# A change to a kernel

A Trainium2 kernel in raw Bass. Each change is traced through the code before it is run; then its result is given, and at the end why.

## The inputs

From the reference program:

~~~python
kernel_name = 'mk_flamingo_gated_d1_seqx_r4_2de49d'
~~~

The reference program's inputs, by name, type and shape:

~~~text
x: float32 [2, 1024, 256]
ctx_768: float32 [2, 64, 192]
mask_1x1xSxS2_bk0: bool [1, 1, 1024, 64]
g_xattn: float32 [1]
g_ffn: float32 [1]
L0_xattn_ln_gamma: float32 [256]
L0_xattn_ln_beta: float32 [256]
L0_xattn_Wq: float32 [256, 1024]
L0_xattn_Wkv: float32 [192, 2048]
L0_xattn_Wo: float32 [1024, 256]
L0_xattn_bo: float32 [256]
L0_ffn_gate_w: float32 [16, 256]
L0_ffn_w1: float32 [16, 256, 512]
L0_ffn_w2: float32 [16, 512, 256]
~~~

## The kernel

This version passes the check below. Parts that the changes do not touch are left out, as marked.

~~~python
from contextlib import ExitStack
import concourse.bass as bass
from concourse import mybir
F32 = mybir.dt.float32
F32R = mybir.dt.float32r
BF16 = mybir.dt.bfloat16
F16 = mybir.dt.float16
U32 = mybir.dt.uint32
I32 = mybir.dt.int32
U8 = mybir.dt.uint8
ALU = mybir.AluOpType
ACT = mybir.ActivationFunctionType
AX = mybir.AxisListType
P = 128
BATCH, SEQ, DIM = 2, 1024, 256
TOKENS = BATCH * SEQ
TILES = TOKENS // P
LAST = TILES - 1
PER_BATCH = SEQ // P
DC = DIM // P
KEYS, CTX = 64, 192
HEADS, HDIM = 16, 64
INNER = HEADS * HDIM
HC = INNER // P
HK = HEADS * KEYS
HALF = HK // 2
EXPERTS, FF = 16, 512
FC = FF // P
CAPACITY = int(1.25 * TOKENS * 2 / EXPERTS)
SLOT_TILES = -(-CAPACITY // P)
SLOTS = [min(P, CAPACITY - P * j) for j in range(SLOT_TILES)]
ROW = DIM + 2
TOKEN, WEIGHT = DIM, DIM + 1
RING = 6
GATHERS = 5
DUMMY = SLOT_TILES * P
EPS = 1e-5
MASKED = 1e30
SCALE = HDIM ** -0.5
class Count:
    def __init__(self, engine, sem):
        self.engine, self.sem, self.k = engine, sem, 0
    def done(self, instruction):
        self.k += 1
        instruction.then_inc(self.sem, 1)
        self.engine.wait_ge(self.sem, self.k)
    def mark(self, instruction):
        self.k += 1
        instruction.then_inc(self.sem, 1)
    def sync(self):
        wait(self.engine, self.sem, self.k)
def exists(t, n=TILES):
    return 0 <= t < n
def wait(engine, sem, value):
    if value > 0:
        engine.wait_ge(sem, value)
def build(nc, x, ctx_in, mask, g_xattn, g_ffn, ln_gamma, ln_beta, wq, wkv, wo, bo, gate_w, w1, w2, out):
    padded = nc.dram_tensor("padded", [EXPERTS * TOKENS, ROW], F32, kind="Internal").ap()
# ... lines 59 to 64 left out
    with ExitStack() as held:
        def sb(name, shape, dt=F32):
            return held.enter_context(nc.sbuf_tensor(name, shape, dt))
        def pb(name, shape, dt=F32):
            return held.enter_context(nc.psum_tensor(name, shape, dt))
        def sem(name):
            return held.enter_context(nc.semaphore(name))
# ... lines 72 to 88 left out
        before = sb("before", [P, P], BF16)
# ... lines 90 to 153 left out
        slot_row = sb("slot_row", [P, 2, 2, 2], U32)
        w2_third = sb("w2_third", [P, 2 * FC, DIM], F32R)
        y_low = sb("y_low", [P - SLOTS[2], DIM])
        raw1 = sb("raw1", [P, 2, DC, FF])
        raw2 = wo_sb[:, :, :].rearrange("p (a c) d -> p a c d", a=2)
        xg = diag[:, 0:GATHERS * SLOT_TILES * ROW].rearrange("p (r k w) -> p r k w", r=GATHERS, k=SLOT_TILES)
        empty = sb("empty", [P, SLOT_TILES, ROW])
        h_first = wkv_a[:, 0:FC * CAPACITY].rearrange("p (c s) -> p c s", c=FC)
        y = wqT[:, 0:2 * SLOT_TILES].rearrange("p (a t) d -> p a t d", a=2)
        def w1_hl(p, k):
            return score_t[:, (4 * p + k) * 1024:(4 * p + k + 1) * 1024].rearrange("p (c f) -> p c f", c=DC)
        def w2_hl(p, k):
            if p == 2:
                return w2_third[:, FC * k:FC * (k + 1)]
            return score_t[:, (4 * p + 2 + k) * 1024:(4 * p + 3 + k) * 1024].rearrange("p (c d) -> p c d", c=FC)
        def h_both(p):
            n = 2 * FC * CAPACITY
            return value_t[:, p * n:(p + 1) * n].rearrange("p (c s) -> p c s", c=FC)
        def h_high_of(p):
            return h_both(p)[:, :, 0:CAPACITY]
        def h_low_of(p):
            return h_both(p)[:, :, CAPACITY + SLOTS[2]:]
        def h_third(p):
            return h_both(p)[:, :, 2 * P:2 * P + 2 * SLOTS[2]]
        def x_hl(p, k):
            n, at = DC * CAPACITY, 4 * FC * CAPACITY
            return value_t[:, at + (2 * p + k) * n:at + (2 * p + k + 1) * n].rearrange("p (c s) -> p c s", c=DC)
        ps_scores = pb("ps_scores", [P, 4, 512])
        ps_pT = pb("ps_pT", [P, 2, 512])
        ps_out = pb("ps_out", [P, 512])
        ps_misc = pb("ps_misc", [P, 512])
        ps_x1T = ps_scores[:, 3, 0:DIM]
        ps_zT = ps_misc[:, 0:DIM]
        def attn_of(t):
            return ps_misc[:, 0:DIM] if t == LAST else ps_out[:, 0:DIM]
        def pT_of(t, k):
            return pT_last[:, k] if t == LAST else pT[:, k]
        ps_logits = ps_scores[:, 2, 0:32].rearrange("p (a e) -> p a e", a=2)
        def count_bank(r):
            bank = ps_scores[:, 0, 0:32] if r >= LATE_PAIR else ps_scores[:, 2, 32:64]
            return bank.rearrange("p (a e) -> p a e", a=2)
        def h_at(t, h):
            if t == 0:
                return h_first[:, 2 * h:2 * h + 2]
            return ps_scores[:, 2 * h:2 * h + 2, 0:CAPACITY]
        def near_end(e):
            return e >= EXPERTS - 2
        def y_bank(e, k):
            n = SLOTS[k]
            if k == 2:
                return ps_misc[0:n, 0:DIM]
            if near_end(e):
                return ps_pT[0:n, k, 0:DIM] if e == EXPERTS - 2 else ps_scores[0:n, k, 0:DIM]
            return ps_out[0:n, k * DIM:(k + 1) * DIM]
        ld_ctx, ld_wv, ld_wo = (sem(f"ld_{n}") for n in ("ctx", "wv", "wo"))
        ld_wk = [sem(f"ld_wk{n}") for n in range(2)]
        ld_wq = [sem(f"ld_wq{n}") for n in range(2)]
        ld_x = [sem(f"ld_x{n}") for n in range(3)]
        ld_gate, ld_small, ld_mask = (sem(f"ld_{n}") for n in ("gate", "small", "mask"))
        consts, diag0, idle_ready = sem("consts"), sem("diag0"), sem("idle_ready")
        gate_centred, rows_sent = sem("gate_centred"), sem("rows_sent")
        filled, out_act, out_dve = sem("filled"), sem("out_act"), sem("out_dve")
        gates_ready, mask_ready = sem("gates_ready"), sem("mask_ready")
        stats1_ready, ln1_ready = sem("stats1_ready"), sem("ln1_ready")
        z1_ready, z1_turned, xn_ready, xn_split = sem("z1_ready"), sem("z1_turned"), sem("xn_ready"), sem("xn_split")
        scored, centred, low_ready, exped0, exped1 = (sem(n) for n in ("scored", "centred", "low_ready", "exped0", "exped1"))
        norm_ready, normed = sem("norm_ready"), sem("normed")
        turned, p_high, p_low, attended = sem("turned"), sem("p_high"), sem("p_low"), sem("attended")
        x1_ready, stats2_ready, ln2_ready = (sem(n) for n in ("x1_ready", "stats2_ready", "ln2_ready"))
        z2_ready, x1_turned, x1T_ready, logits, gated = (sem(n) for n in ("z2_ready", "x1_turned", "x1T_ready", "logits", "gated"))
        gated_read, shifted = sem("gated_read"), sem("shifted")
        x1_stored = [sem(f"x1_stored{k}") for k in range(2)]
        chosen_ready, counted, counts_read, slots_ready = (sem(n) for n in ("chosen_ready", "counted", "counts_read", "slots_ready"))
        spare_stored, empty_ready, empty_stored = sem("spare_stored"), sem("empty_ready"), sem("empty_stored")
        dispatched = [sem(f"dispatched{k}") for k in range(2)]
        dve_done, routing_done, pool_done = sem("dve_done"), sem("routing_done"), sem("pool_done")
        w1_loaded = [sem(f"w1_loaded{k}") for k in range(2)]
        w2_loaded = [sem(f"w2_loaded{k}") for k in range(2)]
        w1_high, w1_low, w2_high, w2_low = (sem(n) for n in ("w1_high", "w1_low", "w2_high", "w2_low"))
        fetched = [sem(f"fetched{k}") for k in range(GATHERS)]
        tailed = [sem(f"tailed{k}") for k in range(GATHERS)]
        added = [sem(f"added{k}") for k in range(2)]
        xg_turned, x_high, x_low = sem("xg_turned"), sem("x_high"), sem("x_low")
        h_made, h_act, h_high, h_low = sem("h_made"), sem("h_act"), sem("h_high"), sem("h_low")
        y_made, y_ready, y_lowered, y_last = sem("y_made"), sem("y_ready"), sem("y_lowered"), sem("y_last")
        JOBS = [("ctx", 0)] + [("kr", n) for n in range(2)]
        JOBS += [("kt", 0), ("gate", 0), ("kt", 1)] + [("q", n) for n in range(HC // 2)]
        JOBS += [("score", n) for n in range(4)] + [("vr", n) for n in range(2)]
        N_FIRST = len(JOBS)
        JOBS += [("score", n) for n in range(4, 6)] + [("vt", n) for n in range(2)] + [("score", n) for n in range(6, HC)]
        N_KEYS = len(JOBS)
        JOBS += [("value", n) for n in range(HC)]
        N_JOBS = len(JOBS)
        JOB_OF = {job: n for n, job in enumerate(JOBS)}
        BANKS = [ps_scores[:, n] for n in range(4)], [ps_pT[:, 0], ps_pT[:, 1], ps_out[:, :], ps_scores[:, 3]]
        JOBS_AFTER = {-2: range(N_FIRST, N_FIRST + 4), -1: range(N_FIRST + 4, N_KEYS + 4), 0: range(N_KEYS + 4, N_JOBS)}
        X_FIRST = 2
        NORMS = ((0, X_FIRST), (X_FIRST, TILES // 2), (TILES // 2, TILES - 4), (TILES - 4, TILES))
        def bank_of(n):
            return BANKS[0][n % 4] if n < N_KEYS else BANKS[1][(n - N_KEYS) % 4]
        SPLIT_W2 = {-2: (0, 1), -1: ()}
        PAIRS = TILES // 2
        LATE_PAIR = PAIRS - 3
        LATE_TILE = 2 * LATE_PAIR + 2
        CONSTS = 7
        block = held.enter_context(nc.Block())
        def steps(step, job=None, jobs_after=None, end=TILES):
            jobs_after = jobs_after or JOBS_AFTER
            for s in range(-2, end):
                step(s, s % 2, s // 2)
                if job:
                    for n in jobs_after.get(s, ()):
                        job(n, *JOBS[n])
        def dispatch_done(engine, r):
            engine.wait_ge(dispatched[r % 2], 64 * (r // 2 + 1))
        def expert_steps(step):
            for e in range(-4, EXPERTS):
                step(e, e % 2, e // 2)
        @block.sync
        def _(sp):
# ... lines 274 to 292 left out
            sp.dma_start(out[TOKENS:TOKENS + DUMMY, :].rearrange("(j p) d -> p j d", p=P),
                         zeros[:, None, :].to_broadcast([P, SLOT_TILES, DIM])).then_inc(spare_stored, 16)
            for e in range(2):
                sp.dma_start(raw1[:, e], w1_load[e]).then_inc(w1_loaded[e], 16)
# ... lines 297 to 301 left out
            def step(s, j, i):
                if s == 2:
                    sp.wait_ge(filled, N_JOBS)
                    for e in range(2):
                        sp.dma_start(raw2[:, e], w2_load[e]).then_inc(w2_loaded[e], 16)
                t, p = s - 3, (j + 1) % 2
                if exists(t):
                    sp.wait_ge(x1_ready, t + 1)
                    sp.dma_start(out[t * P:(t + 1) * P, :], x1[:, p]).then_inc(x1_stored[p], 16)
# ... lines 311 to 313 left out
            def fetch(e):
                if exists(e, EXPERTS):
                    n = e - GATHERS
                    if n >= 0:
                        sp.wait_ge(added[n % 2], SLOT_TILES * 16 * (n // 2 + 1))
                    at, r = e * TOKENS, e % GATHERS
                    sp.dma_start(xg[:, r, 0:2], padded[at:at + 2 * P, :].rearrange("(k p) r -> p k r", p=P)
                                 ).then_inc(fetched[r], 16)
                    if e > 0:
                        sp.dma_start(xg[0:SLOTS[2], r, 2], padded[at + 2 * P:at + CAPACITY, :]).then_inc(fetched[r], 16)
                    sp.dma_start(xg[SLOTS[2]:, r, 2, TOKEN:], padded[at + 2 * P:at + CAPACITY, TOKEN:]).then_inc(tailed[r], 16)
            for e in range(2):
                fetch(e)
            def expert(e, j, i):
                n = e + 3
                if 2 <= n < EXPERTS:
                    sp.wait_ge(w2_low, n - 1)
                    sp.dma_start(raw2[:, n % 2], w2_load[n]).then_inc(w2_loaded[n % 2], 16)
                n = e + 4
                if 2 <= n < EXPERTS:
                    sp.wait_ge(w1_low, n - 1)
                    sp.dma_start(raw1[:, n % 2], w1_load[n]).then_inc(w1_loaded[n % 2], 16)
                if e >= -1:
                    fetch(e + 3)
            expert_steps(expert)
        @block.gpsimd
        def _(pool):
# ... lines 341 to 366 left out
            def first_norms(a, b):
# ... lines 368 to 377 left out
                done.done(pool.tensor_tensor(la, ln_r[:, a:b], mean, ALU.mult))
                pool.tensor_scalar(ln_nb[:, a:b], la, -1.0, None, ALU.mult).then_inc(ln1_ready, 1)
            first_norms(0, X_FIRST)
            def mark_tokens(r):
                if r >= RING // 2:
                    dispatch_done(pool, r - RING // 2)
                at = 2 * r % RING
                done.done(pool.tensor_tensor(z2[:, at:at + 2, :, TOKEN].bitcast(I32), token[:, 2 * r:2 * r + 2, None].to_broadcast([P, 2, 2]),
                                             zeros[:, 0:4].bitcast(I32).rearrange("p (k q) -> p k q", k=2), ALU.add))
            def dispatch(r, k, choices=(0, 1)):
                pool.wait_ge(z2_ready, 2 * r + k + 1)
                for q in choices:
                    pool.indirect_dma_start(padded, bass.IndirectOffsetOnAxis(ap=slot_row[:, r % 2, k, q:q + 1], axis=0),
                                            z2[:, (2 * r + k) % RING, q], None).then_inc(dispatched[r % 2], 16)
            def second_norm(t):
                p = t % 2
                pool.wait_ge(stats2_ready, t + 1)
                if t >= LATE_TILE:
                    pool.tensor_tensor(l2[:, p, 1:2], l2[:, p, 0:1], power[:, 0:1], ALU.pow).then_inc(ln2_ready, 1)
                    return
                wait(pool, z2_ready, t - 1)
                done.done(pool.tensor_tensor(l2[:, p, 0:1], mv2[:, p, 1:2], eps_c[:, :], ALU.add))
                done.done(pool.tensor_tensor(l2[:, p, 1:2], l2[:, p, 0:1], power[:, 0:1], ALU.pow))
                pool.tensor_scalar(l2[:, p, 2:3], mv2[:, p, 0:1], l2[:, p, 1:2], -1.0, ALU.mult, ALU.mult).then_inc(ln2_ready, 1)
            def step(s, j, i):
                if s == 0:
                    first_norms(*NORMS[1])
                def split():
                    t, p = s + 1, (j + 1) % 2
                    if exists(t):
                        pool.wait_ge(xn_ready, t + 1)
                        wait(pool, scored, 2 * (t - 1))
                        done.done(pool.tensor_copy(xn[:, p, 0], xn_full[:, :, :]))
                        pool.tensor_tensor(xn[:, p, 1], xn_full[:, :, :], xn[:, p, 0].bitcast(F32),
                                           ALU.subtract).then_inc(xn_split, 1)
                def normalise():
                    t, p = s - 1, (j + 1) % 2
                    if exists(t):
                        pool.wait_ge(norm_ready, t + 1)
                        pool.tensor_tensor(probs[:, p], probs[:, p], norm[:, p, :, None].to_broadcast([P, HEADS, KEYS]),
                                           ALU.mult).then_inc(normed, 1)
                if 1 <= s <= 2:
                    normalise()
# ... lines 421 to 432 left out
                r = i - 3
                if exists(r, PAIRS) and s < LAST:
                    if j == 0:
                        mark_tokens(r)
# ... lines 437 to 439 left out
                        if r == 0:
                            pool.wait_ge(empty_stored, 16 * SLOT_TILES)
                    dispatch(r, j)
                    if s == LAST - 1:
# ... lines 444 to 450 left out
            pool.tensor_tensor(probs[:, p], probs[:, p], norm[:, p, :, None].to_broadcast([P, HEADS, KEYS]),
                               ALU.mult).then_inc(normed, 1)
            dispatch(PAIRS - 3, 1)
            mark_tokens(PAIRS - 2)
            mark_tokens(PAIRS - 1)
            pool.wait_ge(slots_ready, PAIRS - 1)
            dispatch(PAIRS - 2, 0, (0,))
            second_norm(LAST - 1)
            dispatch(PAIRS - 2, 0, (1,))
            dispatch(PAIRS - 2, 1, (0,))
            second_norm(LAST)
            dispatch(PAIRS - 2, 1, (1,))
            for k in range(2):
                pool.wait_ge(slots_ready, PAIRS + k)
                dispatch(PAIRS - 1, k)
            pool.memset(sent[:, :], 0.0).then_inc(rows_sent, 1)
            for k in range(2):
                pool.wait_ge(x1_stored[k], 16 * TILES // 2)
            pool.wait_ge(spare_stored, 16)
            for e in range(EXPERTS):
                j, i, r = e % 2, e // 2, e % GATHERS
                pool.wait_ge(fetched[r], 32 * (e // GATHERS + 1))
                pool.wait_ge(tailed[r], 16 * (e // GATHERS + 1))
                wait(pool, added[(j + 1) % 2], SLOT_TILES * 16 * (i + j))
                for k in range(SLOT_TILES):
                    if k == SLOT_TILES - 1:
                        pool.wait_ge(y_last, e + 1)
                    elif near_end(e) or k == 0:
                        pool.wait_ge(y_ready, 2 * e + k + 1 if near_end(e) else 2 * e + 2)
                    pool.indirect_dma_start(out, bass.IndirectOffsetOnAxis(ap=xg[0:SLOTS[k], r, k, TOKEN:TOKEN + 1].bitcast(U32), axis=0),
                                            y[0:SLOTS[k], j, k], None, compute_op=ALU.add).then_inc(added[j], 16)
            for k in range(2):
                pool.wait_ge(added[k], SLOT_TILES * 16 * EXPERTS // 2)
        @block.scalar
        def _(act):
            act.dma_start(gate_in[0:EXPERTS, :], gate_w).then_inc(ld_gate, 16)
            act.dma_start(gate_in[EXPERTS:EXPERTS + DC, 0:P], ln_gamma.rearrange("(c p) -> c p", p=P)).then_inc(ld_gate, 16)
            act.dma_start(gate_in[EXPERTS + DC:, 0:P], ln_beta.rearrange("(c p) -> c p", p=P)).then_inc(ld_gate, 16)
            def job(n, kind, a):
                act.wait_ge(filled, n + 1)
                bank = bank_of(n)
                if kind == "ctx":
                    op = act.activation(ctxT[:, 0], bank[:, 0:P], ACT.Copy)
                elif kind == "gate":
                    op = act.activation(small_t[:, 0:EXPERTS], bank[:, 0:EXPERTS], ACT.Copy)
                elif kind in ("kr", "vr"):
                    at = a * INNER // 2
                    op = act.activation(kv_rows[0:HDIM, 0 if kind == "kr" else 1, at:at + INNER // 2], bank[0:HDIM], ACT.Copy)
                elif kind in ("kt", "vt"):
                    if JOB_OF[("vt", 0)] == n:
                        act.wait_ge(ld_small, 16 * 3)
                        act.activation(tgates[:, :], gates[:, :], ACT.Tanh).then_inc(gates_ready, 1)
                    act.wait_ge(diag0, 1 if kind == "kt" else 2)
                    to = (k_diag if kind == "kt" else v_diag)[0:HDIM, 4 * a:4 * a + 4, :, 0:KEYS]
                    op = act.activation(to, bank[0:HDIM].rearrange("p (c b m) -> p c b m", c=4, b=BATCH), ACT.Copy,
                                        scale=-SCALE if kind == "kt" else 1.0)
                elif kind == "q":
                    op = act.activation(wqT[0:HDIM, 2 * a:2 * a + 2].rearrange("p c d -> p (c d)"), bank[0:HDIM], ACT.Copy)
                elif kind == "score":
                    c, q = a // (HC // 2), a % (HC // 2)
                    for b in range(BATCH):
                        op = act.activation(score_w[0][:, c, b, 2 * q * P:(2 * q + 2) * P].rearrange("p (c k) -> p c k", c=2),
                                            bank.rearrange("p (c b k) -> p c b k", c=2, b=BATCH)[:, :, b], ACT.Copy)
                else:
                    b, q = a // (HC // 2), a % (HC // 2)
                    op = act.activation(value_w[0][:, b, 2 * q:2 * q + 2].rearrange("p c d -> p (c d)"), bank, ACT.Copy)
                op.then_inc(out_act, 1)
            for n in range(N_FIRST):
                job(n, *JOBS[n])
            def copy_probs(t, halves=(0, 1)):
                for h in halves:
                    act.wait_ge(turned, 2 * t + h + 1)
                    if t == LAST:
                        act.wait_ge(scored, 2 * TILES)
                    elif h == 0:
                        wait(act, attended, t)
                    act.activation(pT_of(t, 0)[:, 4 * h:4 * h + 4].rearrange("p c n -> p (c n)"), ps_pT[:, h],
                                   ACT.Copy).then_inc(p_high, 1)
            def second_rows(t):
                p = t % 2
                act.wait_ge(ln2_ready, t + 1)
                bias = l2[:, p, 2:3]
                if t >= LATE_TILE:
                    bias = shift[:, p]
                    act.activation(bias, l2[:, p, 2:3], ACT.Copy, scale=l2[:, p, 1:2]).then_inc(shifted, 1)
                    act.wait_ge(shifted, t - LATE_TILE + 1)
                if t >= RING:
                    dispatch_done(act, (t - RING) // 2)
                act.activation(z2[:, t % RING, :, 0:DIM], x1[:, p, None, :].to_broadcast([P, 2, DIM]), ACT.Identity,
                               bias=bias, scale=l2[:, p, 1:2]).then_inc(z2_ready, 1)
            def copy_x1(t):
                act.wait_ge(x1_turned, t + 1)
                wait(act, logits, t)
                act.activation(x1T[:, :, :].rearrange("p c n -> p (c n)"), ps_x1T, ACT.Copy).then_inc(x1T_ready, 1)
            def gate_exp(t):
                p = t % 2
                act.wait_ge(ln2_ready, t + 1)
                act.wait_ge(logits, t + 1)
                wait(act, gated_read, t - 1)
                act.activation(gexp[:, p], ps_logits[:, p], ACT.Exp, scale=l2[:, p, 1:2]).then_inc(gated, 1)
            def probs_exp(t):
                j = t % 2
                act.wait_ge(centred, t + 1)
                act.activation(probs[:, j, 0:8], probs[:, j, 0:8], ACT.Exp, scale=-1.0).then_inc(exped0, 1)
                act.wait_ge(low_ready, t + 1)
                for n in range(8, HEADS):
                    at = (n - 8) * KEYS
                    op = act.activation(probs[:, j, n], ps_scores[:, 1, at:at + KEYS], ACT.Exp, scale=-1.0,
                                        bias=row_low[:, n:n + 1], accum_out=row_sum[:, j, n:n + 1])
                op.then_inc(exped1, 1)
            def step(s, j, i):
# ... lines 562 to 574 left out
                if exists(t):
# ... lines 576 to 579 left out
                    act.activation(z1[:, :], x_all[:, t], ACT.Identity,
                                   bias=ln_nb[:, t:t + 1], scale=ln_r[:, t:t + 1]).then_inc(z1_ready, 1)
                if exists(s - 3):
                    copy_x1(s - 3)
                if exists(s - 3) and s < LAST:
                    gate_exp(s - 3)
                if exists(s):
# ... lines 587 to 605 left out
            def rows_high(t, j):
                if exists(t, EXPERTS):
                    act.wait_ge(xg_turned, t + 1)
                    act.activation(x_hl(j, 0), ps_pT[:, :, 0:CAPACITY], ACT.Copy).then_inc(x_high, 1)
            def expert(e, j, i):
                if e == -1:
                    for k in range(2):
                        act.wait_ge(dispatched[k], 64 * PAIRS // 2)
                    act.dma_start(xg[0:SLOTS[2], 0, 2], padded[2 * P:CAPACITY, :]).then_inc(fetched[0], 16)
                    for t in range(2):
                        rows_high(t, t)
                t = e + 1
                if exists(t, EXPERTS):
                    for h in range(2):
                        act.wait_ge(h_made, 2 * t + h + 1)
                        act.activation(h_at(t, h), ps_scores[:, 2 * h:2 * h + 2, 0:CAPACITY], ACT.Gelu).then_inc(h_act, 1)
                if e >= 0:
                    rows_high(e + 2, j)
                t, p = e + 3, (j + 1) % 2
                if exists(t, EXPERTS):
                    act.wait_ge(w1_loaded[p], 16 * (t // 2 + 1))
                    wait(act, h_made, 2 * (t - 1))
                    if t < 2:
                        act.wait_ge(scored, 2 * TILES)
                    act.activation(w1_hl(p, 0), raw1[:, p], ACT.Copy).then_inc(w1_high, 1)
                for t in SPLIT_W2.get(e, (e + 2,)):
                    if exists(t, EXPERTS):
                        wait(act, y_made, SLOT_TILES * (t - 2))
                        act.wait_ge(w2_loaded[t % 2], 16 * (t // 2 + 1))
                        act.activation(w2_hl(t % 3, 0), raw2[:, t % 2], ACT.Copy).then_inc(w2_high, 1)
                if exists(e, EXPERTS):
                    wait(act, added[j], SLOT_TILES * 16 * i)
                    act.wait_ge(fetched[e % GATHERS], 32 * (e // GATHERS + 1))
                    act.wait_ge(tailed[e % GATHERS], 16 * (e // GATHERS + 1))
                    for k in range(SLOT_TILES):
                        act.wait_ge(y_made, SLOT_TILES * e + (2 if k == 0 and not near_end(e) else k + 1))
                        if k == SLOT_TILES - 1:
                            wait(act, y_last, e)
                            act.activation(y_low[:, :], ps_misc[SLOTS[k]:, 0:DIM], ACT.Copy,
                                           scale=xg[SLOTS[k]:, e % GATHERS, k, WEIGHT:WEIGHT + 1]).then_inc(y_lowered, 1)
                        else:
                            act.activation(y[0:SLOTS[k], j, k], y_bank(e, k), ACT.Copy,
                                           scale=xg[0:SLOTS[k], e % GATHERS, k, WEIGHT:WEIGHT + 1]).then_inc(y_ready, 1)
            expert_steps(expert)
        @block.vector
        def _(dve):
            done = Count(dve, dve_done)
            def job(n, kind, a):
                dve.wait_ge(filled, n + 1)
                bank = bank_of(n)
                if kind == "ctx":
                    dve.wait_ge(out_act, 1)
                    op = dve.tensor_copy(ctxT[0:CTX - P, 1], bank[0:CTX - P, P:2 * P])
                elif kind == "gate":
                    dve.wait_ge(out_act, n + 1)
                    op = dve.tensor_copy(small_t[:, EXPERTS:], bank[:, EXPERTS:DC * EXPERTS + 2 * DC])
                elif kind in ("kr", "vr"):
                    at = a * INNER // 2
                    op = dve.tensor_copy(kv_rows[HDIM:P, 0 if kind == "kr" else 1, at:at + INNER // 2], bank[HDIM:P])
                elif kind in ("kt", "vt"):
                    dve.wait_ge(diag0, 1 if kind == "kt" else 2)
                    to = (k_diag if kind == "kt" else v_diag)[HDIM:P, 4 * a:4 * a + 4, :, KEYS:P]
                    op = dve.tensor_scalar(to, bank[HDIM:P].rearrange("p (c b m) -> p c b m", c=4, b=BATCH),
                                           -SCALE if kind == "kt" else 1.0, None, ALU.mult)
                elif kind == "q":
                    op = dve.tensor_copy(wqT[HDIM:P, 2 * a:2 * a + 2].rearrange("p c d -> p (c d)"), bank[HDIM:P])
                elif kind == "score":
                    dve.wait_ge(out_act, n + 1)
                    c, q = a // (HC // 2), a % (HC // 2)
                    for b in range(BATCH):
                        hi, lo = (score_w[k][:, c, b, 2 * q * P:(2 * q + 2) * P].rearrange("p (c k) -> p c k", c=2) for k in range(2))
                        op = dve.tensor_tensor(lo, bank.rearrange("p (c b k) -> p c b k", c=2, b=BATCH)[:, :, b],
                                               hi.bitcast(F32), ALU.subtract)
                else:
                    dve.wait_ge(out_act, n + 1)
                    b, q = a // (HC // 2), a % (HC // 2)
# ... lines 682 to 684 left out
            def stats(a, b):
                for m in range(a, b):
                    done.mark(dve.bn_stats(stats1[:, m], x_all[:, m]))
                done.sync()
                for m in range(a, b):
                    dve.bn_aggr(mv1[:, m], stats1[:, m]).then_inc(stats1_ready, 1)
            def seen_keys():
                dve.wait_ge(ld_mask, 16)
                done.done(dve.tensor_scalar(mask_b[:, :, :], mask8[:, :, :], -1.0, -MASKED, ALU.add, ALU.mult))
                done.done(dve.tensor_reduce(seen[:, :], mask8[:, :, :], AX.X, ALU.max))
                done.done(dve.reciprocal(seen_r[:, :], seen[:, :]))
                dve.tensor_scalar(nan_row[:, :], seen_r[:, :], 0.0, None, ALU.mult).then_inc(mask_ready, 1)
            dve.memset(zeros[:, :], 0.0).then_inc(idle_ready, 1)
            job(0, *JOBS[0])
            dve.wait_ge(ld_gate, 48)
            done.done(dve.tensor_reduce(gate_mean[:, 0:1], gate_in[0:EXPERTS, :], AX.X, ALU.add))
            done.done(dve.tensor_scalar(gate_mean[:, 1:2], gate_mean[:, 0:1], 1.0 / DIM, None, ALU.mult))
            dve.tensor_scalar(gate_in[0:EXPERTS, :], gate_in[0:EXPERTS, :], gate_mean[:, 1:2], -1.0, ALU.subtract, ALU.mult
# ... lines 703 to 717 left out
            def counts_of(r):
                dve.wait_ge(counted, r + 1)
                for k in range(2):
                    op = dve.tensor_tensor(rsel[:, k], chosen[:, k],
                                           count_bank(r)[:, k, None, :].to_broadcast([P, 2, EXPERTS]), ALU.mult)
                op.then_inc(counts_read, 1)
            def second_stats(t):
                p = t % 2
                done.sync()
                dve.wait_ge(z2_ready, t - 1)
                done.done(dve.bn_aggr(mv2[:, p], stats2[:, :]))
                dve.tensor_scalar(l2[:, p, 2:3], mv2[:, p, 0:1], -1.0, None, ALU.mult)
                dve.tensor_scalar(l2[:, p, 0:1], mv2[:, p, 1:2], EPS, None, ALU.add).then_inc(stats2_ready, 1)
            def step(s, j, i):
                r = i - 2 if j == 1 else i - 3
# ... lines 733 to 735 left out
                def low(h):
                    if exists(s - 2):
                        dve.wait_ge(p_high, 2 * (s - 2) + h + 1)
                        dve.tensor_tensor(pT[:, 1, 4 * h:4 * h + 4].rearrange("p c n -> p (c n)"), ps_pT[:, h],
                                          pT[:, 0, 4 * h:4 * h + 4].rearrange("p c n -> p (c n)").bitcast(F32),
                                          ALU.subtract).then_inc(p_low, 1)
# ... lines 742 to 794 left out
                if exists(t1):
                    nan = nan_row[:, t1 % PER_BATCH:t1 % PER_BATCH + 1]
                    done.sync()
                    wait(dve, normed, t1 - 1)
                    dve.tensor_scalar(norm[:, p1], row_inv[:, :], nan, None, ALU.add).then_inc(norm_ready, 1)
                if s == 1:
                    for n in JOBS_AFTER[0]:
# ... lines 802 to 849 left out
            def low_probs(t, h):
                dve.wait_ge(p_high, 2 * t + h + 1)
                dve.tensor_tensor(pT_of(t, 1)[:, 4 * h:4 * h + 4].rearrange("p c n -> p (c n)"), ps_pT[:, h],
                                  pT_of(t, 0)[:, 4 * h:4 * h + 4].rearrange("p c n -> p (c n)").bitcast(F32),
                                  ALU.subtract).then_inc(p_low, 1)
            def first_residual(t):
                p = t % 2
                dve.wait_ge(attended, t + 1)
                dve.wait_ge(x1_stored[p], 16 * (t // 2))
                dve.wait_ge(z2_ready, t - 1)
                dve.scalar_tensor_tensor(x1[:, p], attn_of(t), tgates[:, 0:1], x_all[:, t], ALU.mult, ALU.add).then_inc(x1_ready, 1)
                dve.wait_ge(x1_ready, t + 1)
                done.mark(dve.bn_stats(stats2[:, :], x1[:, p]))
            def begin(r, a, b):
                dve.wait_ge(gated, 2 * r + b)
                link.done(dve.tensor_scalar(gden[:, a:b, :], gexp[:, a:b, :], 1.0, None, ALU.add))
                link.done(dve.reciprocal(prob0[:, a:b, :], gden[:, a:b, :]))
                dve.tensor_scalar(prob[:, a:b, :], prob0[:, a:b, :], -1.0, None, ALU.max).then_inc(gated_read, b - a)
                dve.wait_ge(gated_read, 2 * r + b)
                for k in range(a, b):
                    link.mark(dve.max(top[:, k], prob[:, k]))
            def find(a, b):
                link.sync()
                for k in range(a, b):
                    link.mark(dve.max_index(top_i[:, k], top[:, k], prob[:, k]))
            def choose(r, a, b):
                n = b - a
                link.done(dve.tensor_tensor(chosen[:, a:b, :, :], iota_f[:, None, None, :].to_broadcast([P, n, 2, EXPERTS]),
                                            top_i[:, a:b, 0:2, None].to_broadcast([P, n, 2, EXPERTS]), ALU.is_equal))
                with nc.allow_low_precision(reason="counts of 0, 1 and 2 are exact"):
                    dve.tensor_reduce(both[:, a:b, :], chosen[:, a:b, :, :].rearrange("p k q e -> p k e q"), AX.X, ALU.add
                                      ).then_inc(chosen_ready, 1)
                link.done(dve.scalar_tensor_tensor(den[:, a:b, :], top[:, a:b, 0:1], 1e-6, top[:, a:b, 1:2], ALU.add, ALU.add))
                link.done(dve.reciprocal(rden[:, a:b, :], den[:, a:b, :]))
                at = 2 * r % RING
                link.mark(dve.scalar_tensor_tensor(z2[:, at + a:at + b, :, WEIGHT], top[:, a:b, 0:2], tgates[:, 1:2],
                                                   rden[:, a:b, :].to_broadcast([P, n, 2]), ALU.mult, ALU.mult))
            def place(r, a, b, n):
                dve.wait_ge(counts_read, n)
                link.done(dve.tensor_reduce(rank[:, a:b, :], rsel[:, a:b, :, :], AX.X, ALU.add))
                dispatch_done(dve, r - 2)
                dve.scalar_tensor_tensor(slot_row[:, r % 2, a:b], top_i[:, a:b, 0:2], float(TOKENS), rank[:, a:b, :], ALU.mult, ALU.add
                                         ).then_inc(slots_ready, 1)
                for k in range(a, b):
                    link.done(dve.tensor_tensor(running[:, :], running[:, :], both[:, k], ALU.add))
            def counts_of_one(k):
                dve.wait_ge(counted, PAIRS + k)
                dve.tensor_tensor(rsel[:, k], chosen[:, k], count_bank(PAIRS - 1)[:, k, None, :].to_broadcast([P, 2, EXPERTS]), ALU.mult
                                  ).then_inc(counts_read, 1)
# ... lines 899 to 907 left out
            dve.wait_ge(normed, t - 1)
            dve.tensor_scalar(norm[:, p], row_inv[:, :], nan, None, ALU.add).then_inc(norm_ready, 1)
            low_probs(LAST - 1, 0)
            low_probs(LAST - 1, 1)
# ... lines 912 to 935 left out
            def rows_low(t, j):
                if exists(t, EXPERTS):
                    dve.wait_ge(x_high, t + 1)
                    dve.tensor_tensor(x_hl(j, 1), ps_pT[:, :, 0:CAPACITY], x_hl(j, 0).bitcast(F32), ALU.subtract).then_inc(x_low, 1)
            def expert(e, j, i):
                if e == -1:
# ... lines 942 to 944 left out
                if exists(t, EXPERTS):
                    for h in range(2):
                        fs, n = slice(2 * h, 2 * h + 2), 2 * P
                        dve.wait_ge(h_act, 2 * t + h + 1)
                        wait(dve, y_made, SLOT_TILES * (t - 1))
                        dve.tensor_copy(h_high_of(p)[:, fs], h_at(t, h)).then_inc(h_high, 1)
                        dve.wait_ge(h_high, 2 * t + h + 1)
                        dve.tensor_tensor(h_low_of(p)[:, fs], h_at(t, h)[:, :, 0:n], h_high_of(p)[:, fs, 0:n].bitcast(F32), ALU.subtract)
                        dve.tensor_tensor(h_third(p)[:, fs, SLOTS[2]:], h_at(t, h)[:, :, n:], h_high_of(p)[:, fs, n:].bitcast(F32),
                                          ALU.subtract).then_inc(h_low, 1)
                if e >= 0:
                    rows_low(e + 2, j)
                t, p = e + 3, (j + 1) % 2
                if exists(t, EXPERTS):
                    if t == 0:
                        dve.wait_ge(rows_sent, 1)
                    dve.wait_ge(w1_high, t + 1)
                    dve.tensor_tensor(w1_hl(p, 1), raw1[:, p], w1_hl(p, 0).bitcast(F32), ALU.subtract).then_inc(w1_low, 1)
                for t in SPLIT_W2.get(e, (e + 2,)):
                    if exists(t, EXPERTS):
                        dve.wait_ge(w2_high, t + 1)
                        dve.tensor_tensor(w2_hl(t % 3, 1), raw2[:, t % 2], w2_hl(t % 3, 0).bitcast(F32), ALU.subtract
                                          ).then_inc(w2_low, 1)
                if exists(e, EXPERTS):
                    n = SLOTS[2]
                    wait(dve, added[j], SLOT_TILES * 16 * i)
                    dve.wait_ge(fetched[e % GATHERS], 32 * (e // GATHERS + 1))
                    dve.wait_ge(tailed[e % GATHERS], 16 * (e // GATHERS + 1))
                    dve.wait_ge(y_lowered, e + 1)
                    dve.scalar_tensor_tensor(y[0:n, j, 2], y_bank(e, 2), xg[0:n, e % GATHERS, 2, WEIGHT:WEIGHT + 1], y_low[:, :], ALU.mult, ALU.add
                                             ).then_inc(y_last, 1)
            expert_steps(expert)
        @block.tensor
        def _(pe):
            def job(n, kind, a):
                bank = bank_of(n)
                wait(pe, out_act, n - 3)
                wait(pe, out_dve, n - 3)
                if kind == "ctx":
                    pe.wait_ge(consts, 1)
                    pe.wait_ge(ld_ctx, 16)
                    pe.transpose(bank[:, 0:P], ctx_sb[:, 0:P], ident[:, :])
                    op = pe.transpose(bank[0:CTX - P, P:2 * P], ctx_sb[:, P:CTX], ident[:, :])
                elif kind == "gate":
                    pe.wait_ge(gate_centred, 1)
                    rows = EXPERTS + 2 * DC
                    pe.transpose(bank[:, 0:rows], gate_in[:, 0:P], ident[0:rows, 0:rows])
                    op = pe.transpose(bank[:, rows:rows + EXPERTS], gate_in[0:EXPERTS, P:2 * P],
                                      ident[0:EXPERTS, 0:EXPERTS])
                elif kind in ("kr", "vr"):
                    if kind == "kr":
                        pe.wait_ge(ld_wk[a], 32)
                        pe.wait_ge(out_act, 1)
                        pe.wait_ge(out_dve, 1)
                    elif a == 0:
                        pe.wait_ge(ld_wv, 32)
                    at = (INNER if kind == "vr" else 0) + a * INNER // 2
                    pe.matmul(bank, ctxT[:, 0], wkv_a[:, at:at + INNER // 2], start=True, stop=False)
                    op = pe.matmul(bank, ctxT[0:CTX - P, 1], wkv_b[:, at:at + INNER // 2], start=False, stop=True)
                elif kind in ("kt", "vt"):
                    rows = "kr" if kind == "kt" else "vr"
                    pe.wait_ge(out_act, JOB_OF[(rows, a)] + 1)
                    pe.wait_ge(out_dve, JOB_OF[(rows, a)] + 1)
                    for q in range(4):
                        at = (4 * a + q) * P
                        op = pe.transpose(bank[:, q * P:(q + 1) * P], kv_rows[:, 0 if kind == "kt" else 1, at:at + P], ident[:, :])
                elif kind == "q":
                    if a % 2 == 0:
                        pe.wait_ge(ld_wq[a // 2], 16)
                    for q in range(2):
                        for c in range(DC):
                            at = (2 * a + q) * P
                            op = pe.transpose(bank[:, (q * DC + c) * P:(q * DC + c + 1) * P], wq_sb[:, c, at:at + P], ident[:, :])
                elif kind == "score":
                    c, q = a // (HC // 2), a % (HC // 2)
                    if c == 0:
                        pe.wait_ge(out_act, JOB_OF[("q", q)] + 1)
                        pe.wait_ge(out_dve, JOB_OF[("q", q)] + 1)
                    for k in range(2):
                        op = pe.matmul(bank[:, k * 2 * P:(k + 1) * 2 * P], wqT[:, 2 * q + k, c * P:(c + 1) * P],
                                       k_diag[:, 2 * q + k].rearrange("p b m -> p (b m)"), start=True, stop=True)
                else:
                    b, q = a // (HC // 2), a % (HC // 2)
                    if a == 0:
# ... lines 1029 to 1041 left out
            def keep_busy(n):
                for _ in range(n):
                    pe.matmul(ps_misc[:, :], idle_rows[:, 0:P], idle_rows, start=True, stop=True)
# ... lines 1045 to 1050 left out
            PARTS = ((0, 0), (1, 0), (0, 1))
            def batch_of(t):
                return t // PER_BATCH
# ... lines 1054 to 1086 left out
            def turn_x1(t):
                pe.wait_ge(x1_ready, t + 1)
                wait(pe, x1T_ready, t)
                for c in range(DC):
                    op = pe.transpose(ps_x1T[:, c * P:(c + 1) * P], x1[:, t % 2, c * P:(c + 1) * P], ident[:, :])
                op.then_inc(x1_turned, 1)
            def router(t):
                pe.wait_ge(x1T_ready, t + 1)
                wait(pe, gated, t)
                for c in range(DC):
                    op = pe.matmul(ps_logits[:, t % 2], x1T[:, c], gateT[c], start=c == 0, stop=c == DC - 1)
                op.then_inc(logits, 1)
# ... lines 1099 to 1125 left out
            def count_one(k):
                wait(pe, counts_read, PAIRS - 1 + k)
                pe.wait_ge(chosen_ready, PAIRS + k)
                to = count_bank(PAIRS - 1)
                pe.matmul(to[:, k], ones_b[:, :], running[:, :], start=True, stop=False)
                pe.matmul(to[:, k], before[:, :], both[:, k], start=False, stop=True).then_inc(counted, 1)
            def step(s, j, i):
                if exists(s - 2):
# ... lines 1134 to 1171 left out
            def turn(e, j, i):
                t = e + 2
                if exists(t, EXPERTS):
                    wait(pe, x_low, t)
                    pe.wait_ge(fetched[t % GATHERS], 32 * (t // GATHERS + 1))
                    for k in range(SLOT_TILES):
                        m = SLOTS[k]
                        for c in range(DC):
                            op = pe.transpose(ps_pT[:, c, k * P:k * P + m], xg[0:m, t % GATHERS, k, c * P:(c + 1) * P], ident[0:m, 0:m])
                    op.then_inc(xg_turned, 1)
            def first_product(e, j, i):
                t, p = e + 1, (j + 1) % 2
                if exists(t, EXPERTS):
                    pe.wait_ge(x_low, t + 1)
                    pe.wait_ge(w1_low, t + 1)
                    for f in range(FC):
                        if e == -1 and f == FC // 2:
                            turn(e, j, i)
                        if f % 2 == 0:
                            wait(pe, h_act if t == 1 else h_low, 2 * (t - 1) + f // 2 + 1)
                        for c in range(DC):
                            for a, b in PARTS:
                                op = pe.matmul(ps_scores[:, f, 0:CAPACITY], w1_hl(p, a)[:, c, f * P:(f + 1) * P],
                                               x_hl(p, b)[:, c], start=c == 0 and (a, b) == PARTS[0],
                                               stop=c == DC - 1 and (a, b) == PARTS[-1])
                        if f % 2 == 1:
                            op.then_inc(h_made, 1)
            def second_product(e, j, i):
                if exists(e, EXPERTS):
                    pe.wait_ge(w2_low, e + 1)
                    pe.wait_ge(h_low, 2 * e + 2)
                    for k in range(SLOT_TILES - 1):
                        if k == 0 and not near_end(e):
                            wait(pe, y_ready, 2 * e)
                        for f in range(FC):
                            for a, b in PARTS:
                                op = pe.matmul(y_bank(e, k), (h_low_of(j) if a else h_high_of(j))[:, f, k * P:(k + 1) * P], w2_hl(e % 3, b)[:, f],
                                               start=f == 0 and (a, b) == PARTS[0], stop=f == FC - 1 and (a, b) == PARTS[-1])
                        op.then_inc(y_made, 1)
                    wait(pe, y_last, e)
                    at = P * (SLOT_TILES - 1)
                    def third(f, low):
                        if low:
                            return pe.matmul(y_bank(e, 2), h_high_of(j)[:, f, at:], w2_hl(e % 3, 1)[:, f], start=False, stop=False)
                        return pe.matmul(ps_misc[:, 0:DIM], h_third(j)[:, f], w2_hl(e % 3, 0)[:, f], start=f == 0, stop=f == FC - 1)
                    for f in range(FC - 1):
                        third(f, False)
                        third(f, True)
                    third(FC - 1, True)
                    third(FC - 1, False).then_inc(y_made, 1)
            def expert(e, j, i):
                if e < 0:
                    if e == -2:
                        keep_busy(40)
                        turn(e, j, i)
                        keep_busy(8)
                    first_product(e, j, i)
                else:
                    first_product(e, j, i)
                    turn(e, j, i)
                    second_product(e, j, i)
            expert_steps(expert)
_INS = ['x', 'ctx_768', 'mask_1x1xSxS2_bk0', 'g_xattn', 'g_ffn', 'L0_xattn_ln_gamma', 'L0_xattn_ln_beta',
        'L0_xattn_Wq', 'L0_xattn_Wkv', 'L0_xattn_Wo', 'L0_xattn_bo', 'L0_ffn_gate_w', 'L0_ffn_w1', 'L0_ffn_w2']
def kernel(**inputs):
    import numpy as _np
    import concourse.bacc as _bacc
    from concourse import mybir as _mybir
    from concourse.bass_utils import run_bass_kernel_spmd as _run
    nc = _bacc.Bacc("TRN2", target_bir_lowering=False, num_devices=1)
    arrays, args = {}, []
    for name in _INS:
        a = _np.ascontiguousarray(inputs[name])
        arrays[f"in_{name}_dram"] = a
        args.append(nc.dram_tensor(f"in_{name}_dram", a.shape, _mybir.dt.from_np(a.dtype), kind="ExternalInput").ap())
    out = nc.dram_tensor("out_dram", (TOKENS + DUMMY, DIM), F32, kind="ExternalOutput").ap()
    build(nc, *args, out)
    r = _run(nc, [arrays], core_ids=[0])
    return r.results[0]["out_dram"][:TOKENS].reshape(BATCH, SEQ, DIM)
~~~

## The check

Each version is built for the chip and then run in the instruction-level simulator with its race detector on. The run must end, and the outputs must be finite and agree with the reference within bounds. A version can fail by a data race, a semaphore race, a deadlock, NaN or inf, wrong values, a read of memory that it has not written, or a refusal by the build. The simulator fills memory that was never written with NaN and refuses most reads of bytes that still belong to an earlier tile. The race detector takes semaphore waits and drains, with what follows from them, as order. Queue order serves between TensorE's matmuls and transposes, except in the row-tile case below; on another engine it does not order a compute instruction's write after an earlier compute instruction's read, whatever the distance. It also counts as data races, when nothing orders them, two engines on one PSUM bank and 32-partition quadrant, reads included; two matmuls from different row tiles of one tiling mode into one bank and quadrant; and two Pool instructions in which different Q7 cores both read or both write the same 16 partitions, the cores being counted from each operand's start partition. A wait on an engine's compute instruction covers its earlier compute instructions. Most reads of SBUF or PSUM bytes last written under another tensor's name are refused, padding included.

## Change 1, to the kernel above

~~~diff
--- before.py
+++ after.py
@@ -196,15 +196,10 @@
             if t == 0:
                 return h_first[:, 2 * h:2 * h + 2]
             return ps_scores[:, 2 * h:2 * h + 2, 0:CAPACITY]
-        def near_end(e):
-            return e >= EXPERTS - 2
-        def y_bank(e, k):
-            n = SLOTS[k]
-            if k == 2:
-                return ps_misc[0:n, 0:DIM]
-            if near_end(e):
-                return ps_pT[0:n, k, 0:DIM] if e == EXPERTS - 2 else ps_scores[0:n, k, 0:DIM]
-            return ps_out[0:n, k * DIM:(k + 1) * DIM]
+        def y_tile(e, k):
+            if e == EXPERTS - 1:
+                return ps_scores[:, k, 0:DIM]
+            return ps_misc[:, 0:DIM] if k == 1 else ps_out[:, k // 2 * DIM:(k // 2 + 1) * DIM]
         ld_ctx, ld_wv, ld_wo = (sem(f"ld_{n}") for n in ("ctx", "wv", "wo"))
         ld_wk = [sem(f"ld_wk{n}") for n in range(2)]
         ld_wq = [sem(f"ld_wq{n}") for n in range(2)]
@@ -475,8 +470,8 @@
                 for k in range(SLOT_TILES):
                     if k == SLOT_TILES - 1:
                         pool.wait_ge(y_last, e + 1)
-                    elif near_end(e) or k == 0:
-                        pool.wait_ge(y_ready, 2 * e + k + 1 if near_end(e) else 2 * e + 2)
+                    else:
+                        pool.wait_ge(y_ready, 2 * e + k + 1)
                     pool.indirect_dma_start(out, bass.IndirectOffsetOnAxis(ap=xg[0:SLOTS[k], r, k, TOKEN:TOKEN + 1].bitcast(U32), axis=0),
                                             y[0:SLOTS[k], j, k], None, compute_op=ALU.add).then_inc(added[j], 16)
             for k in range(2):
@@ -628,24 +623,26 @@
                     if t < 2:
                         act.wait_ge(scored, 2 * TILES)
                     act.activation(w1_hl(p, 0), raw1[:, p], ACT.Copy).then_inc(w1_high, 1)
+                def result(k):
+                    if exists(e, EXPERTS):
+                        act.wait_ge(y_made, SLOT_TILES * e + k + 1)
+                        act.activation(y[0:SLOTS[k], j, k], y_tile(e, k)[0:SLOTS[k]], ACT.Copy,
+                                       scale=xg[0:SLOTS[k], e % GATHERS, k, WEIGHT:WEIGHT + 1]).then_inc(y_ready, 1)
+                if exists(e, EXPERTS):
+                    wait(act, added[j], SLOT_TILES * 16 * i)
+                    act.wait_ge(fetched[e % GATHERS], 48 * (e // GATHERS + 1))
+                result(0)
                 for t in SPLIT_W2.get(e, (e + 2,)):
                     if exists(t, EXPERTS):
                         wait(act, y_made, SLOT_TILES * (t - 2))
                         act.wait_ge(w2_loaded[t % 2], 16 * (t // 2 + 1))
                         act.activation(w2_hl(t % 3, 0), raw2[:, t % 2], ACT.Copy).then_inc(w2_high, 1)
+                result(1)
                 if exists(e, EXPERTS):
-                    wait(act, added[j], SLOT_TILES * 16 * i)
-                    act.wait_ge(fetched[e % GATHERS], 32 * (e // GATHERS + 1))
-                    act.wait_ge(tailed[e % GATHERS], 16 * (e // GATHERS + 1))
-                    for k in range(SLOT_TILES):
-                        act.wait_ge(y_made, SLOT_TILES * e + (2 if k == 0 and not near_end(e) else k + 1))
-                        if k == SLOT_TILES - 1:
-                            wait(act, y_last, e)
-                            act.activation(y_low[:, :], ps_misc[SLOTS[k]:, 0:DIM], ACT.Copy,
-                                           scale=xg[SLOTS[k]:, e % GATHERS, k, WEIGHT:WEIGHT + 1]).then_inc(y_lowered, 1)
-                        else:
-                            act.activation(y[0:SLOTS[k], j, k], y_bank(e, k), ACT.Copy,
-                                           scale=xg[0:SLOTS[k], e % GATHERS, k, WEIGHT:WEIGHT + 1]).then_inc(y_ready, 1)
+                    act.wait_ge(y_made, SLOT_TILES * (e + 1))
+                    wait(act, y_last, e)
+                    act.activation(y_low[:, :], y_tile(e, 2)[SLOTS[2]:], ACT.Copy,
+                                   scale=xg[SLOTS[2]:, e % GATHERS, 2, WEIGHT:WEIGHT + 1]).then_inc(y_lowered, 1)
             expert_steps(expert)
         @block.vector
         def _(dve):
@@ -971,7 +968,7 @@
                     dve.wait_ge(fetched[e % GATHERS], 32 * (e // GATHERS + 1))
                     dve.wait_ge(tailed[e % GATHERS], 16 * (e // GATHERS + 1))
                     dve.wait_ge(y_lowered, e + 1)
-                    dve.scalar_tensor_tensor(y[0:n, j, 2], y_bank(e, 2), xg[0:n, e % GATHERS, 2, WEIGHT:WEIGHT + 1], y_low[:, :], ALU.mult, ALU.add
+                    dve.scalar_tensor_tensor(y[0:n, j, 2], y_tile(e, 2)[0:n], xg[0:n, e % GATHERS, 2, WEIGHT:WEIGHT + 1], y_low[:, :], ALU.mult, ALU.add
                                              ).then_inc(y_last, 1)
             expert_steps(expert)
         @block.tensor
@@ -1201,19 +1198,22 @@
                     pe.wait_ge(w2_low, e + 1)
                     pe.wait_ge(h_low, 2 * e + 2)
                     for k in range(SLOT_TILES - 1):
-                        if k == 0 and not near_end(e):
+                        if k == 0:
+                            wait(pe, y_last, e)
+                        else:
                             wait(pe, y_ready, 2 * e)
                         for f in range(FC):
                             for a, b in PARTS:
-                                op = pe.matmul(y_bank(e, k), (h_low_of(j) if a else h_high_of(j))[:, f, k * P:(k + 1) * P], w2_hl(e % 3, b)[:, f],
+                                op = pe.matmul(y_tile(e, k), (h_low_of(j) if a else h_high_of(j))[:, f, k * P:(k + 1) * P], w2_hl(e % 3, b)[:, f],
                                                start=f == 0 and (a, b) == PARTS[0], stop=f == FC - 1 and (a, b) == PARTS[-1])
                         op.then_inc(y_made, 1)
-                    wait(pe, y_last, e)
+                    if e < EXPERTS - 1:
+                        pe.wait_ge(y_ready, 2 * e + 1)
                     at = P * (SLOT_TILES - 1)
                     def third(f, low):
                         if low:
-                            return pe.matmul(y_bank(e, 2), h_high_of(j)[:, f, at:], w2_hl(e % 3, 1)[:, f], start=False, stop=False)
-                        return pe.matmul(ps_misc[:, 0:DIM], h_third(j)[:, f], w2_hl(e % 3, 0)[:, f], start=f == 0, stop=f == FC - 1)
+                            return pe.matmul(y_tile(e, 2)[0:SLOTS[2]], h_high_of(j)[:, f, at:], w2_hl(e % 3, 1)[:, f], start=False, stop=False)
+                        return pe.matmul(y_tile(e, 2), h_third(j)[:, f], w2_hl(e % 3, 0)[:, f], start=f == 0, stop=f == FC - 1)
                     for f in range(FC - 1):
                         third(f, False)
                         third(f, True)
~~~

### Trace

1. The diff, hunk by hunk.
 - `near_end` and `y_bank` go and `y_tile(e, k)` arrives: e = 15 uses ps_scores banks 0, 1, 2. Otherwise k = 0 is ps_out columns 0:256, k = 1 is ps_misc 0:256 and k = 2 is ps_out 256:512.
 - Pool: the wait before the scatter of k = 0 or 1 is now `y_ready` at 2e+k+1 for every e.
 - ACT: the result copies are split. There is one wait on `added`, one on `fetched` with the factor 48, then `result(0)`, the w2 split, `result(1)` and the `y_low` copy. The `tailed` wait is gone.
 - DVE: the operand of the last combination is renamed.
 - PE: k = 0 waits on `y_last` e, k = 1 on `y_ready` 2e, and the third tile on `y_ready` 2e+1 when e < 15. Operands are renamed.

2. Constants. CAPACITY = int(1.25 * 2048 * 2 / 16) = 320, SLOT_TILES = 3, SLOTS = [128, 128, 64], and GATHERS = 5. `y_tile(e, k)[0:SLOTS[k]]` is 128, 128 or 64 partitions of 256 fp32 columns, which is 1 KiB, so each stays inside one 2 KiB bank. `h_third(j)[:, f]` has 128 columns, matching 128 output partitions in `y_tile(e, 2)`. The shapes hold. The slice `y_tile(e, 2)[SLOTS[2]:]` is partitions 64 to 127, matching `y_low` with its 64 partitions.

3. New PSUM use at e = 0, before any result is copied. PE writes ps_out 0:256 for k = 0 and ps_misc 0:256 for k = 1. Does an earlier reader still hold either bank? ps_misc was already written in full by `keep_busy(40)` at e = -2, on PE itself, so queue order covers PE after PE, and the earlier readers had to be settled for that write, which the change leaves alone. ps_out was already the first write target at e = 0 in the old `y_bank`, with no wait either (`wait(pe, y_ready, 0)` is empty). The new `wait(pe, y_last, 0)` is empty as well. Both banks are therefore in the same state as before at this point, and nothing new reads them before the ACT copy.

4. Steady-state bank sharing. k = 0 and k = 2 share bank ps_out. PE writing k = 2 of e waits for `y_ready` 2e+1, the ACT read of k = 0. PE writing k = 0 of e+1 waits for `y_last` e+1, the DVE read of k = 2, which itself follows `y_lowered`, the ACT read. k = 1 of e+1 in ps_misc waits for `y_ready` 2e+2, the second copy of e. Does the second group's `start` in ps_out wipe the first? Per the Trainium skill's PSUM page, a first matmul clears the written bits of the bank, not its data, and the k = 0 group is complete by then. These close.

5. The ACT wait: `act.wait_ge(fetched[e % GATHERS], 48 * (e // GATHERS + 1))`. Which increments reach `fetched[0]`? In `fetch(0)` SP issues one DMA into `xg[:, 0, 0:2]` with `.then_inc(fetched[r], 16)`. The `if e > 0` DMA is skipped for e = 0, and ACT issues it at e = -1 with `.then_inc(fetched[0], 16)`. The last DMA in `fetch` increments `tailed[r]`, not `fetched[r]`. The sum is 16 + 16 = 32.
 For e = 1, `fetched[1]` also gets 16 + 16 = 32, and `tailed[1]` gets 16. Every other waiter uses 32 for `fetched` and 16 for `tailed`: PE in `turn`, Pool, and DVE. The value 48 would be the sum of the two, as if all three DMAs shared one semaphore, but the diff changes no `then_inc` in `fetch`.

6. Can a later fetch supply the missing 16? The next user of slot 0 is `fetch(5)`, called from `expert(2)` on SP. Here n = 0, and SP first runs `sp.wait_ge(added[0], SLOT_TILES * 16 * 1)`, which is 48. Increments of `added[0]` come only from Pool's scatters of even experts. Pool's e = 0, k = 0 scatter needs `pool.wait_ge(y_ready, 1)`. The only producer of `y_ready` is `result(k)` on ACT, and `result(0)` at e = 0 comes after the wait for 48. The cycle is: ACT waits `fetched[0]` >= 48 (value 32), SP waits `added[0]` >= 48 (value 0), Pool waits `y_ready` >= 1 (value 0), back to ACT.

7. Could some printed-out section raise `fetched[0]` further? Parts of `step` are left out. An extra increment there would make the passing waits for 32 fall short of the real DMAs that PE and DVE need. The printed waits (32 per round, on three engines) fit two DMAs per round exactly, and the diff touches none of the left-out lines.

8. State of the others at the stop. PE finishes k = 0 and k = 1 of e = 0 (`y_ready` 0 needs no wait), then stops at `pe.wait_ge(y_ready, 1)`. DVE at e = 0 reaches `dve.wait_ge(w2_high, t + 1)` with t = 2. That w2 split now stands after `result(0)` on ACT, so `w2_high` stays at 2 and DVE stops there. All five engines are stopped, and no DMA in flight touches `fetched[0]`.

9. The removed `tailed` wait on ACT. The scale of `y_low` reads `xg[64:, r, 2, WEIGHT]`, bytes that the tail DMA writes. If the `fetched` wait were satisfiable, that read would lack an order from its own semaphore. It is never reached, because ACT stops before any result copy.

10. The split of w2 placed between the two results: for e = 0 it waits `y_made` at SLOT_TILES * (2 - 2) = 0 and `w2_loaded[0]` at 32. The earlier splits (t = 0 and 1) run at e = -2 under `SPLIT_W2`, where `result(0)` does nothing because `exists(-2, 16)` is false. These early steps pass unhindered, so the stop comes exactly at e = 0.

11. Weighing. The wait for 48 at e = 0 is certain on every schedule, since 32 is all that can arrive before ACT moves. The missing order on the tail is behind that wait and cannot occur. Nothing new that runs before the stop leaves a pair of accesses unordered (step 3). The forecast is a hang in the expert phase at the first expert, with ACT on `fetched[0]`, Pool and PE on `y_ready`, SP on `added[0]` at the latest and DVE on `w2_high`.

Verdict before the run: it deadlocks (chance of passing: 2 in 100).

### Result

The version deadlocked.

~~~text
DeadlockException: Deadlock detected!
simulate(): machine quiescent with 22 timeline(s) still parked — deadlock:
  Core 0: ACT waits for SP, SP waits for DVE, DVE waits for ACT.
  Core 0: ACT is stuck at I-1550 (EventSemaphore, just before kernel.py:629): fetched0 (Sem172) is 32 and must be >= 48. SP I-147 (DMACopy, kernel.py:315) would add 16, but comes 7 instructions after I-136, where SP is stuck; 5 more instructions would add to it.
  C
~~~

## Trying a fix

Step 5 found this fault: `fetched0` stands at 32 while ACT wants 48, because the tail DMA increments `tailed`. Step 9 found the unordered `y_low` scale behind it. The ACT wait must return to 32 and a separate `tailed` wait must accompany it.

~~~diff
--- before.py
+++ after.py
@@ -631,5 +631,6 @@
                 if exists(e, EXPERTS):
                     wait(act, added[j], SLOT_TILES * 16 * i)
-                    act.wait_ge(fetched[e % GATHERS], 48 * (e // GATHERS + 1))
+                    act.wait_ge(fetched[e % GATHERS], 32 * (e // GATHERS + 1))
+                    act.wait_ge(tailed[e % GATHERS], 16 * (e // GATHERS + 1))
                 result(0)
                 for t in SPLIT_W2.get(e, (e + 2,)):
~~~

Two DMAs of 16 per round satisfy the wait for 32, and the tail DMA satisfies the 16 on `tailed`, ahead of the `y_low` scale. The new risk is what the hang hid: the alternation of ps_out between k = 0 and k = 2, and the w2 split between the results. Their waits on `y_ready`, `y_last` and `y_lowered` form no cycle and cover each bank's readers, and expert 15 has three banks of its own, so a pass is likely. Chance of passing: 91 in 100.

The patched version passed the check.

The run confirms that every wait can now be met and that the check finds no race; the patched version was not run on a chip. The patch cures the fault: it takes back the single wait for 48 and keeps the rest of the change. The `tailed` line was not tested alone. Only the `y_low` copy needs it on ACT, so it could also stand just before that copy; where it is, it also holds back `result(0)` and `result(1)`.

## Why change 1 failed

The deciding rule comes from the code: a wait must be met by increments that do not depend on anything the waiter does after that wait. An increment from its earlier work may count, as the 16 from the DMA that ACT issues at e = -1 does. Before the change ACT had one wait for each semaphore, 32 a round on `fetched` and 16 on `tailed`. A chip would hang too: the semaphore count is the same, and the Trainium skill's page on debugging hangs lists unsatisfiable waits as a cause.

The trace in hindsight. The forecast was right, and step 5 decided it. One detail of step 5 is false: PE in `turn` waits only on `fetched`. Of the three engines it names, Pool and DVE also wait on `tailed`.

Step 6 is false in its cycle, "SP waits `added[0]` >= 48 (value 0)": SP does not reach that wait at e = 2. It stops at e = 1 on `sp.wait_ge(w2_low, n - 1)`, which with n = 4 needs 3 while the value is 2. DVE raises it only after `w2_high` reaches 3, and ACT makes that copy after `result(0)`, behind its own wait. That agrees with the printed cycle of ACT, SP and DVE. Step 11's "SP on `added[0]` at the latest" leaves room for that earlier stop and holds.

Step 7 argued past the left-out parts of `step`; the printed value settles that doubt. Step 9's missing `tailed` order was hidden by the hang and was not run alone; the patched version restores the wait. Step 3's account of earlier readers rested partly on left-out lines.

To carry over. When a change merges or moves semaphore waits, or alters their counts, sum the increments each semaphore gets per round; the loads of one round may be split over several semaphores. Then follow each later increment back through every wait its engine meets first, to see whether it depends on the waiter getting past its wait.
